# A change to a kernel

A Trainium2 kernel in Tile. Each change is traced through the code before it is run; then its result is given, and at the end why.

## The inputs

From the reference program:

~~~python
kernel_name = 'mk_hybrid_d4_jaxref_r8_e2a317'
~~~

The reference program's inputs, by name, type and shape:

~~~text
L0_attn_a_x: float32 [4, 512, 128]
L0_attn_a_rms1_w: float32 [128]
L0_attn_a_rms2_w: float32 [128]
L0_attn_a_in_proj_w: float32 [512, 128]
L0_attn_a_conv_w: float32 [256, 4]
L0_attn_a_conv_b: float32 [256]
L0_attn_a_x_proj_w: float32 [40, 256]
L0_attn_a_dt_proj_w: float32 [256, 8]
L0_attn_a_dt_proj_b: float32 [256]
L0_attn_a_A_log: float32 [256, 16]
L0_attn_a_D_skip: float32 [256]
L0_attn_a_out_proj_w: float32 [128, 256]
L0_attn_a_fc1_w: float32 [256, 128]
L0_attn_a_fc1_b: float32 [256]
L0_attn_a_fc2_w: float32 [256, 256]
L0_attn_a_fc2_b: float32 [256]
L0_attn_a_fc3_w: float32 [128, 256]
L0_attn_a_fc3_b: float32 [128]
L0_attn_b_Wq: float32 [128, 128]
L0_attn_b_bq: float32 [128]
L0_attn_b_Wk: float32 [128, 128]
L0_attn_b_bk: float32 [128]
L0_attn_b_Wv: float32 [128, 128]
L0_attn_b_bv: float32 [128]
L0_attn_b_Wo: float32 [128, 128]
L0_attn_b_bo: float32 [128]
L0_ffn_weight: float32 [128, 128]
L0_ffn_alpha: float32 [1]
L0_ffn_bias: float32 [128]
L1_attn_a_Wq: float32 [128, 128]
L1_attn_a_Wk: float32 [128, 128]
L1_attn_a_Wv: float32 [128, 128]
L1_attn_a_Wo: float32 [128, 128]
L1_attn_a_bo: float32 [128]
L1_attn_b_Wq: float32 [16, 128, 64]
L1_attn_b_Wk: float32 [16, 128, 64]
L1_attn_b_Wv: float32 [16, 128, 64]
L1_attn_b_Wp: float32 [1024, 128]
L1_attn_b_bp: float32 [128]
L1_ffn_k0: bool [256, 512]
L1_ffn_k1: bool [512, 512]
L1_ffn_k2: bool [512, 128]
L1_ffn_s0: float32 []
L1_ffn_s1: float32 []
L1_ffn_s2: float32 []
L2_attn_a_WQ: float32 [128, 128]
L2_attn_a_WK: float32 [128, 128]
L2_attn_a_WV: float32 [128, 128]
L2_attn_b_Wq: float32 [128, 128]
L2_attn_b_bq: float32 [128]
L2_attn_b_Wk: float32 [128, 128]
L2_attn_b_bk: float32 [128]
L2_attn_b_Wv: float32 [128, 128]
L2_attn_b_bv: float32 [128]
L2_attn_b_Wo: float32 [128, 128]
L2_attn_b_bo: float32 [128]
L2_ffn_gate_w: float32 [128, 8]
L2_ffn_gate_b: float32 [8]
L2_ffn_w1: float32 [8, 128, 512]
L2_ffn_b1: float32 [8, 512]
L2_ffn_w2: float32 [8, 512, 128]
L2_ffn_b2: float32 [8, 128]
L3_attn_a_norm_w: float32 [128]
L3_attn_a_norm_b: float32 [128]
L3_attn_a_W_in: float32 [128, 512]
L3_attn_a_conv_w: float32 [256, 4]
L3_attn_a_conv_b: float32 [256]
L3_attn_a_x_proj_w: float32 [256, 33]
L3_attn_a_dt_w: float32 [256]
L3_attn_a_dt_b: float32 [256]
L3_attn_a_A_log: float32 [256, 16]
L3_attn_a_D: float32 [256]
L3_attn_a_W_out: float32 [256, 128]
L3_attn_b_Wq: float32 [128, 128]
L3_attn_b_bq: float32 [128]
L3_attn_b_Wk: float32 [128, 128]
L3_attn_b_bk: float32 [128]
L3_attn_b_Wv: float32 [128, 128]
L3_attn_b_bv: float32 [128]
L3_attn_b_W1: float32 [128, 128]
L3_attn_b_b1: float32 [128]
L3_attn_b_W2: float32 [128, 16]
L3_attn_b_b2: float32 [16]
L3_ffn_w_gate: int32 [384, 128]
L3_ffn_w_up: int32 [384, 128]
L3_ffn_w_down: int32 [128, 384]
~~~

## The kernel

This version passes the check below. Parts that the changes do not touch are left out, as marked.

~~~python
from contextlib import ExitStack
import heapq
import numpy as np
import concourse.bass as bass
import concourse.tile as tile
from concourse import mybir
from concourse._compat import with_exitstack
F32 = mybir.dt.float32
F32R = mybir.dt.float32r
BF16 = mybir.dt.bfloat16
I32 = mybir.dt.int32
U8 = mybir.dt.uint8
AF = mybir.ActivationFunctionType
ALU = mybir.AluOpType
AX = mybir.AxisListType
P = 128
NB = 4
T = 512
NC = 4
BIG = 1.0e30
SLOT = T + 4
ORDER = (
# ... lines 23 to 30 stand in the diff
    "L0a": dict(us=6, bc=(2, 2), dts=6, dA=4, hs=4, hc=8, t=(35, 75), per=58),
    "L3a": dict(us=4, bc=(2, 1), dts=4, dA=3, hs=3, hc=4, t=(35, 75), per=58),
}
PACKS = {
    "L0a_s": (("z", 256), ("fc1", 256)),
    "L0a_p": (
        ("xp", 512), ("u", 256), ("out", 256), ("fc2", 512), ("fc3", 256), ("fb3", 128), ("vec", 6), ("A", 32),
        ("rms", 2), ("fb", 4), ("xd", 16), ("dtw", 256), ("rsel", 128),
    ),
    "L0f": (("w", 128), ("bias", 128), ("alpha", 1)),
    "L0b_s": (("q", 512), ("k", 512), ("v", 128)),
    "L0b_p": (("qb", 4), ("kb", 4), ("vb", 128), ("o", 128), ("ob", 128), ("smask", 6)),
    "L1a_s": (("q", 128), ("k", 128), ("v", 128)),
    "L1a_p": (("o", 128), ("ob", 128), ("tri", 128), ("lower", 128), ("bmask", 512), ("hmask", 16)),
    "L1b_s": (("q", 1024), ("k", 1024), ("v", 1024)),
    "L1b_p": (("o", 1024), ("ob", 128), ("k2", 8), ("ones", 32)),
# ... lines 47 to 52 left out
    "L3a_p": (
        ("xp", 512), ("u", 256), ("out", 256), ("xd", 256), ("vec", 8), ("A", 32), ("nrm", 2), ("rsel", 128),
# ... lines 55 to 60 left out
    at, n = {}, 0
# ... lines 62 to 64 left out
        at[f] = n
        n += w
    return at, n
def cut(c):
    return slice(c * P, c * P + P)
class Wide:
    def __init__(self, tiles):
        self.tiles = tiles
# ... lines 73 to 77 left out
class Net:
    def __init__(self, ctx, tc, a):
        self.tc, self.nc, self.a = tc, tc.nc, a
        self.n, self.turn, self.layer = 0, {}, None
        def pool(name, bufs, **kw):
            return ctx.enter_context(tc.tile_pool(name=name, bufs=bufs, **kw))
        self.cp, self.sm = pool("cp", 1), pool("sm", 4)
        self.pp = pool("pp", 1, space=bass.MemoryType.PSUM)
# ... lines 86 to 103 left out
    def f(self, tag, bufs=2, dt=F32, cols=T):
        return self.wk.tile([P, cols], dt, tag=tag, name=self.nm(tag), bufs=bufs)[:]
    def fr(self, tag, bufs=2, cols=T):
        return self.f(tag, bufs, F32R, cols)
    def f4(self, tag, bufs=2):
        return self.f(tag, bufs).rearrange("p (c i) -> p c i", c=NC)
    def g(self, dt=F32, cols=T):
        n = self.nm("w")
        return self.wp.tile([P, cols], dt, tag=n, name=n, bufs=1)[:]
    def stage(self, dt=F32, cols=T):
        return self.cp.tile([P, T], dt, tag="stage", name=self.nm("stage"), bufs=3)[:, :cols]
    def small(self, shape, tag, dt=F32, bufs=3):
        return self.sm.tile(list(shape), dt, tag=tag, name=self.nm(tag), bufs=bufs)
    def psum(self, use="acc", shape=None):
        i = self.turn[self.layer, use] = self.turn.get((self.layer, use), -1) + 1
        turns = TURNS.get(self.layer, USES)[use]
        tag = turns[i % len(turns)]
        t = self.pp.tile([P, T], F32, tag=tag, name=self.nm(tag), bufs=BANKS[tag])
        if shape is None:
            return t[:]
        n = int(np.prod(shape))
        names = "abcd"[:len(shape)]
        return t[:, :n].rearrange(f"p ({' '.join(names)}) -> p {' '.join(names)}", **dict(zip(names, shape)))
# ... lines 127 to 148 left out
        at, _ = place(PACKS[name])
# ... lines 150 to 157 left out
        tiles = []
# ... lines 159 to 163 left out
    def wsplit(self, name, scale=None):
        hi, lo = [], []
        for s in self.blocks(name):
            if scale is not None:
                scale(s)
# ... lines 169 to 176 left out
    def acc(self, out, pairs):
# ... lines 178 to 194 left out
    def rsqrt(self, v, eps, n=NC):
# ... lines 196 to 199 left out
        t = self.small((P, n), f"rt{n}")
        nc.vector.tensor_scalar(y[:].bitcast(I32), ve[:].bitcast(I32), -0.5, float(0x5F3759DF), ALU.mult, ALU.add)
# ... lines 202 to 224 left out
    def to_fm(self, xt, use="acc"):
        tp = self.psum(use)
        for c in range(NC):
            self.nc.tensor.transpose(tp[:, cut(c)], xt[:, c, :], self.ident[:])
        return tp
    def split_fm(self, tp, pad=0, bufs=4):
        nc = self.nc
        hi, lo = (self.fr("xhl", bufs, pad + T) for _ in range(2))
# ... lines 233 to 235 left out
        nc.scalar.copy(hi[:, pad:], tp)
        nc.vector.tensor_tensor(lo[:, pad:], tp, hi[:, pad:].bitcast(F32), ALU.subtract)
# ... lines 238 to 245 left out
    def ln_fm(self, b, keep=0, bufs=4):
        xt, _, _ = self.ln(b, keep)
        return self.split_fm(self.to_fm(xt, "pre"), bufs=bufs)
# ... lines 249 to 254 left out
    def final(self, parts, use="acc"):
        po = self.psum(use, (NC, P))
        for c in range(NC):
            self.acc(po[:, c, :], [(lf(cut(c)), rhs) for lf, rhs in parts])
        return po
    def prep_L0f(self):
# ... lines 261 to 264 left out
        ab = self.small((P, 1), "l0f_abs", bufs=1)
        nc.vector.tensor_reduce(ab[:], wt, AX.X, ALU.add, apply_absolute_value=True)
        pd = self.psum()
        self.acc(pd[:, 0:1], [(self.ones[:], ab[:])])
        dl = self.small((P, 2), "l0f_d", bufs=1)
# ... lines 270 to 291 left out
    def prep_L1f(self):
# ... lines 293 to 314 left out
        s = self.small((P, 3), "l1f_s", bufs=1)
# ... lines 316 to 320 left out
    def L1f(self, b, w):
        return [(0, 1.5, self.L1f_(b, w))]
    def L1f_(self, b, w):
# ... lines 324 to 327 left out
        for m in range(4):
            ph = self.psum("mm")
            c = cut(m)
            self.acc(ph, [(w["w0"][:, c], hi), (w["w0"][:, c], lo)])
            t = self.f("t")
            nc.scalar.activation(t, ph, AF.Relu, scale=w["s"][:, 0:1])
# ... lines 334 to 338 left out
        for m in range(4):
            ph = self.psum("mm")
# ... lines 341 to 344 left out
            self.acc(ph, pairs)
            h1.append(self.f("h1", 4))
            nc.scalar.activation(h1[m], ph, AF.Relu, scale=w["s"][:, 1:2])
# ... lines 348 to 352 left out
    def prep_L3f(self):
        nc = self.nc
        w = {}
        s = float(np.float32(1.0 / 127.0))
# ... lines 357 to 376 left out
    def L3f(self, b, w):
        return [(0, 2.0, self.L3f_(b, w))]
    def L3f_(self, b, w):
# ... lines 380 to 383 left out
        for m in range(3):
            pg, pu = self.psum("mm"), self.psum("S")
            self.acc(pg, self.p3(w["gu"], cut(m), x))
            self.acc(pu, self.p3(w["gu"], cut(3 + m), x))
            t = self.f("h", 6)
            nc.scalar.activation(t, pg, AF.Tanh, scale=0.5)
# ... lines 390 to 395 left out
    def prep_mamba(self, pre, rms=None):
        nc = self.nc
        w = self.wplain(pre + "_p")
# ... lines 399 to 404 left out
        for t in self.blocks(pre + "_taps"):
# ... lines 406 to 412 left out
        cb = self.small((P, 2), pre + "cb", bufs=1)
        nc.vector.tensor_scalar(cb[:], w["vec"][:, 0:2], 0.5, None, ALU.mult)
        w["cb"] = cb
        def scale(s):
# ... lines 417 to 420 left out
        w.update(self.wsplit(pre + "_s", scale))
        yield
        an = w["A"]
# ... lines 424 to 426 left out
        tiles = []
# ... lines 428 to 433 left out
    def mamba_a(self, x, w, s):
        nc = self.nc
        n = s["bufs"]
        us, zs = s["us"], s["zs"] = [], []
        for h in range(2):
            pu = self.psum("mm")
# ... lines 440 to 443 left out
            cv, u = self.f("cv"), self.f("us", n["us"])
# ... lines 445 to 447 left out
            us.append(u)
            yield
        for h in range(2):
            pz = self.psum("mm")
            yield from self.slow(pz, self.p3(w["z"], cut(h), x, slice(3, 3 + T)))
            z = self.f("zs", n["us"])
            nc.scalar.activation(z, pz, AF.Tanh, scale=0.5)
# ... lines 455 to 462 left out
    def mamba_s(self, w, s):
        nc = self.nc
        us = s["us"]
        xp, xd, vec = w["xp"], w["xd"], w["vec"]
        a, m = [self.f("al") for _ in range(2)], [self.f("em") for _ in range(2)]
        if "dtw" in w:
            pr = self.psum("mm")
            self.acc(pr[:8], [(xd[:, 8 * kc:8 + 8 * kc], us[kc]) for kc in range(2)])
            dr = self.f("dr", 1)
            nc.scalar.copy(dr[:8], pr[:8])
            yield
            for h in range(2):
                pd = self.psum("mm")
                self.acc(pd, [(w["dtw"][:8, cut(h)], dr[:8])])
# ... lines 477 to 479 left out
        else:
            pd = self.psum("mm")
            yield from self.slow(pd, [(xd[:, cut(kc)], us[kc]) for kc in range(2)], 1)
            for h in range(2):
                for o, fn in ((a, AF.Identity), (m, AF.Abs)):
                    nc.scalar.activation(o[h], pd, fn, scale=vec[:, 6 + h:7 + h], bias=vec[:, 2 + h:3 + h])
                yield
        for k in range(2):
            pb = self.psum("mm")
            yield from self.slow(pb, [(xp[:, cut(2 * k + kc)], us[kc]) for kc in range(2)], 1)
            s[k] = self.f(f"bc{k}", s["bufs"]["bc"][k])
# ... lines 491 to 493 left out
        for h in range(2):
            nc.scalar.activation(m[h], m[h], AF.Exp, scale=-1.0)
# ... lines 496 to 500 left out
        for h in range(2):
# ... lines 502 to 505 left out
            nc.vector.tensor_tensor(a[h], dt[h], us[h], ALU.mult)
            yield
    def mamba_d(self, h, s):
        nc = self.nc
        for r in range(2):
            c, o = slice(64 * r, 64 * r + 64), slice(64 - 64 * r, 128 - 64 * r)
            for n in ("dt", "du"):
                v = s[n + "32"][h]
                d = self.fr(n + "s", s["bufs"]["dts"])
# ... lines 515 to 518 left out
    def mamba_b(self, half, w, s):
        nc = self.nc
        us, zs, Bb, Cb, n = s["us"], s["zs"], s[0], s[1], s["bufs"]
        for gg in range(4):
            mms = []
            for j in range(4):
# ... lines 525 to 527 left out
                pdt = self.psum("S")
                nc.tensor.matmul(pdt, sel, s["dt"][q], start=True, stop=True)
                dA = self.f("dA", n["dA"])
                nc.scalar.activation(dA, pdt, AF.Exp, scale=w["A"][:, g:g + 1])
                pdu = self.psum("S")
                nc.tensor.matmul(pdu, sel, s["du"][q], start=True, stop=True)
                nc.vector.tensor_tensor(pdu, pdu, Bb, ALU.mult)
                hs = self.f("hs", n["hs"])
                nc.vector.tensor_tensor_scan(hs, dA, pdu, 0.0, ALU.mult, ALU.add)
                hc = self.f("hc", n["hc"])
                nc.gpsimd.tensor_tensor(hc, hs, Cb, ALU.mult)
                mms.append(lambda j=j, hc=hc: nc.tensor.matmul(
                    py[32 * j:32 * j + 32, :], w["rsel"][:, 32 * gg:32 * gg + 32], hc,
# ... lines 541 to 544 left out
            if not gg:
                py = self.psum()
            self.together(mms)
            yield
        u = us[half]
        nc.vector.scalar_tensor_tensor(u, u, w["vec"][:, 4 + half:5 + half], py, ALU.mult, ALU.add)
        nc.vector.tensor_tensor(u, u, zs[half], ALU.mult)
        yield
    def mamba_o(self, w, s):
        return self.final([(lambda c, kc=kc: s["us"][kc][:, c], w["out"][:, cut(kc)]) for kc in range(2)])
    def mamba(self, w, s, first, last):
        t, n = s["bufs"]["t"], s["bufs"]["per"] / 35
        return [
            (0, 1.1, first), (t[0], 2.0, self.mamba_s(w, s)),
            (t[1] - 10, 2.0, self.mamba_d(0, s)), (t[1], n, self.mamba_b(0, w, s)),
            (t[1] + 17 * n - 10, 2.0, self.mamba_d(1, s)), (t[1] + 17.5 * n, n, self.mamba_b(1, w, s)),
            (t[1] + 35 * n, 3.0, last),
        ]
    def prep_L0a(self):
        return self.prep_mamba("L0a", True)
    def L0a(self, b, w):
        s = {"bufs": MAMBA["L0a"]}
        return self.mamba(w, s, self.L0a_a(b, w, s), self.L0a_b(b, w, s))
    def L0a_a(self, b, w, s):
# ... lines 569 to 578 left out
        x = self.split_fm(self.to_fm(xs, "mm"), 3)
        yield
        yield from self.mamba_a(x, w, s)
    def L0a_b(self, b, w, s):
# ... lines 583 to 595 left out
        x2s = self.split_fm(self.to_fm(x2))
        yield
        h1 = []
        for m in range(2):
            ph = self.psum()
            self.acc(ph, self.p3(w["fc1"], cut(m), x2s))
# ... lines 602 to 605 left out
        for m in range(2):
            ph = self.psum()
            self.acc(ph, [(w["fc2"][:, cut(2 * kc + m)], h1[kc]) for kc in range(2)])
# ... lines 609 to 615 left out
    def prep_L3a(self):
        return self.prep_mamba("L3a")
    def L3a(self, b, w):
        s = {"bufs": MAMBA["L3a"]}
        return self.mamba(w, s, self.L3a_a(b, w, s), self.L3a_b(b, w, s))
    def L3a_a(self, b, w, s):
# ... lines 622 to 629 left out
        tp = self.to_fm(xs, "mm")
        t = self.f("cv")
        nc.scalar.activation(t, tp, AF.Identity, scale=w["nrm"][:, 0:1], bias=w["nrm"][:, 1:2])
# ... lines 633 to 638 left out
    def prep_att8(self, pre):
        w = self.wsplit(pre + "_s")
        yield
        w.update(self.wplain(pre + "_p"))
        yield
        return w
    def strips(self, w, n, hg, x):
        nc = self.nc
        pq = self.psum("pre")
        self.acc(pq, self.p3(w[n], cut(hg), x))
        t = self.f("t")
        nc.scalar.activation(t, pq, AF.Identity, bias=w[n + "b"][:, hg:hg + 1])
# ... lines 651 to 656 left out
    def values(self, w, x, bufs=8):
        nc = self.nc
        out = []
        for c in range(NC):
            v = self.f("vp", bufs).rearrange("p (h d) -> p h d", h=16)
            nc.gpsimd.memset(v, 0.0)
            nc.gpsimd.memset(v[:, :, 8:9], 1.0)
            pv = self.psum("pre")
            self.acc(pv[:, :P], self.p3t(w["v"], slice(0, P), x, cut(c)))
            i = pv[:, :P].rearrange("p (h d) -> p h d", h=16)
# ... lines 667 to 671 left out
        return out
    def heads_tm(self, o, v, r):
        self.nc.vector.tensor_tensor(
            o.rearrange("p c (h d) -> p c h d", d=8), v[:, :, :, 0:8],
            r.unsqueeze(3).broadcast_to(list(r.shape) + [8]), ALU.mult,
        )
    def project(self, at, wo):
        af = self.f("af", 1)
        self.nc.scalar.copy(af, self.to_fm(at))
        return self.final([(lambda c: af[:, c], wo)])
    def att8(self, b, w, per, scale, causal):
        s = {}
        out = [(0, 4.0, self.att8_i(b, w, s)), (10 + 1.7 * per, per / 6, self.att8_v(w, s))]
        for hg in range(4):
            t = 10 + hg * per
            out += [
                (t, per / 3, self.att8_p(hg, w, s)), (t + 1.05 * per, per / 5, self.att8_s(hg, w, s, causal)),
                (t + 2.3 * per, per / 5, self.att8_t(b, hg, w, s, scale, causal)),
            ]
        return out
    def att8_i(self, b, w, s):
        s["x"] = self.ln_fm(b, 1)
        self.addb(b, w["ob"])
        yield
    def att8_v(self, w, s):
        s["vp"] = self.values(w, s["x"], 6)
        yield
    def att8_p(self, hg, w, s):
        nc = self.nc
        x = s["x"]
        k = self.strips(w, "k", hg, x)
        yield
        km = []
        for h in range(4):
            t = self.fr("km", 12)
            nc.gpsimd.tensor_scalar(t, k.bitcast(F32), w["smask"][:, 2 + h:3 + h], 1.0, ALU.mult, ALU.mult)
            km.append(t)
        yield
        s[hg] = km, self.strips(w, "q", hg, x)
        yield
    def att8_s(self, hg, w, s, causal):
        nc = self.nc
        km, q = s[hg]
        mt = self.mmt[hg % 2]
        for c in range(NC):
            n = P * (c + 1) if causal else T
            for h in range(4):
                o = self.psum("S")
                nc.tensor.matmul(o[:, :n], q[:, cut(c)], km[h][:, :n], start=True, stop=not causal)
                if causal:
                    nc.tensor.matmul(
                        o[:, n - P:n], self.mask["ident2"][:], self.mask["neg_ij"][:], start=False, stop=True
                    )
                nc.vector.tensor_reduce(mt[:, c, 32 * h + 24:32 * h + 25], o[:, :n], AX.X, ALU.max, negate=True)
            yield
        q2 = self.fr("q2")
        nc.vector.tensor_tensor(q2, q.bitcast(F32), self.to_fm(mt, "mx"), ALU.add)
        s[hg] = km, q2
        yield
    def att8_t(self, b, hg, w, s, scale, causal):
        nc = self.nc
        km, q2 = s.pop(hg)
        vp = s["vp"]
        for c in range(NC):
            i0 = c * P if causal else 0
            mms = []
            for h in range(4):
                o = self.psum("mm")
                nc.tensor.matmul(o[:, i0:], km[h][:, cut(c)], q2[:, i0:], start=True, stop=not causal)
                if causal:
                    nc.tensor.matmul(
                        o[:, i0:i0 + P], self.mask["ident2"][:], self.mask["neg_ji"][:], start=False, stop=True
                    )
                p = self.f("p", 8)
                nc.scalar.activation(p[:, i0:], o[:, i0:], AF.Exp, scale=scale)
                mms.append(lambda h=h, p=p: nc.tensor.matmul(
                    po[32 * h:32 * h + 32, i0:], vp[c][:, 4 * hg + h, :], p[:, i0:],
                    start=(c == 0), stop=(c == NC - 1),
                ))
            if not c:
                po = self.psum()
            self.together(mms)
            yield
        os = self.f4("os")
        nc.scalar.copy(os, po.rearrange("p (c i) -> p c i", c=NC))
        if hg == 0:
            s["at"] = self.f4("at", 1)
        v = self.to_fm(os, "tr").rearrange("p (c h d) -> p c h d", c=NC, h=4)
        r = self.small((P, NC, 4), "a8_r")
        nc.vector.reciprocal(r[:], v[:, :, :, 8])
        self.heads_tm(s["at"][:, :, 32 * hg:32 * hg + 32], v, r[:])
        yield
        if hg == 3:
            self.addp(b, self.project(s["at"], w["o"]))
            yield
    def prep_L0b(self):
        return self.prep_att8("L0b")
    def L0b(self, b, w):
        return self.att8(b, w, 14, 19.5 / 128.0, False)
    def prep_L2b(self):
        return self.prep_att8("L2b")
    def L2b(self, b, w):
        return self.att8(b, w, 12, float(1.0 / np.sqrt(np.float32(8.0))), True)
    def prep_L1a(self):
        w = self.wsplit("L1a_s")
        yield
        w.update(self.wplain("L1a_p"))
        yield
        return w
    def feature(self, w, x, tag):
        nc = self.nc
        pq = self.psum("mm")
        self.acc(pq, self.p3(w, slice(0, P), x))
        e = self.f("e")
        nc.vector.tensor_scalar(e, pq, 0.0, None, ALU.min)
        nc.scalar.activation(e, e, AF.Exp)
        q = self.f(tag)
        nc.vector.scalar_tensor_tensor(q, pq, 0.0, e, ALU.max, ALU.add)
        return q
    def L1a(self, b, w):
        s = {}
        return [(0, 4.0, self.L1a_a(b, w, s)), (30, 1.5, self.L1a_b(b, w, s))]
    def L1a_a(self, b, w, s):
        nc = self.nc
        x = self.ln_fm(b)
        self.addb(b, w["ob"])
        yield
        q = self.feature(w["q"], x, "q")
        k = self.feature(w["k"], x, "k")
        yield
        vp = self.values(w, x)
        yield
        kt = self.f4("kt")
        nc.scalar.copy(kt.rearrange("p c i -> p (c i)"), self.to_fm(k.rearrange("p (c i) -> p c i", c=NC)))
        pk = self.psum()
        self.acc(pk, [(w["lower"], k)])
        qk = self.f("qk", 1)
        nc.vector.tensor_tensor(qk, q, pk, ALU.mult)
        yield
        pz = self.psum("acc", (NC, 16))
        for c in range(NC):
            self.acc(pz[:, c, :], [(qk[:, cut(c)], w["hmask"])])
        z = self.small((P, NC, 16), "la_z")
        nc.vector.tensor_scalar(z[:], pz, 1e-6, None, ALU.add)
        nc.vector.reciprocal(z[:], z[:])
        s.update(q=q, k=k, vp=vp, kt=kt, z=z)
        yield
    def L1a_b(self, b, w, s):
        nc = self.nc
        q, k, vp, kt, z = (s[n] for n in ("q", "k", "vp", "kt", "z"))
        at = self.f4("at")
        sacc = self.psum()
        for c in range(NC):
            cs = cut(c)
            po = self.psum()
            if c:
                sb = self.f("sb")
                nc.vector.tensor_tensor(sb, sacc, w["bmask"], ALU.mult)
            if c < NC - 1:
                nc.tensor.matmul(
                    sacc, kt[:, c, :], vp[c].rearrange("p h d -> p (h d)"),
                    start=(c == 0), stop=(c == NC - 2), skip_group_check=True,
                )
            for hg in range(4):
                qz = self.f4("qz")
                nc.gpsimd.tensor_tensor(
                    qz, q[:, cs].unsqueeze(1).broadcast_to([P, 4, P]),
                    w["hmask"][:, 4 * hg:4 * hg + 4].unsqueeze(2).broadcast_to([P, 4, P]), ALU.mult,
                )
                pS = self.psum("mm")
                self.acc(pS, [(k[:, cs], qz.rearrange("p h i -> p (h i)"))])
# ... lines 843 to 847 left out
                o = po[:, cut(hg)]
                if c:
                    nc.tensor.matmul(o, sb[:, cut(hg)], q[:, cs], start=True, stop=False)
                for h in range(4):
                    nc.tensor.matmul(
                        po[32 * h:32 * h + 32, cut(hg)], vp[c][:, 4 * hg + h, :], p[:, h, :],
# ... lines 854 to 856 left out
            os = self.f4("os")
            nc.scalar.copy(os.rearrange("p g i -> p (g i)"), po)
            v = self.to_fm(os, "S").rearrange("p (c h d) -> p c h d", c=1, h=16)
# ... lines 860 to 863 left out
    def prep_L1b(self):
        nc = self.nc
        w = self.wsplit("L1b_s")
        yield
        w.update(self.wplain("L1b_p"))
        w["K2"] = []
        for h in range(8):
            t = self.g(F32R)
            r = slice(64, 128)
            nc.vector.tensor_copy(t[r, :], w["k2"][r, h:h + 1].broadcast_to([64, T]))
            w["K2"].append(t)
        yield
        return w
    def L1b(self, b, w):
        s = {}
        per = 12.5
        out = [(0, 4.0, self.L1b_i(b, w, s))]
        for pr in range(8):
            t = 10 + pr * per
            out += [
                (t, per / 3, self.L1b_p(pr, w, s)), (t + 1.05 * per, per / 3, self.L1b_s(pr, w, s)),
                (t + 2.3 * per, per / 5, self.L1b_t(b, pr, w, s)),
            ]
        return out
    def L1b_i(self, b, w, s):
        s["x"] = self.ln_fm(b, 1)
        self.addb(b, w["ob"])
        yield
    def L1b_p(self, pr, w, s):
        nc = self.nc
        lo, hi = slice(0, 64), slice(64, 128)
        x = s["x"]
# ... lines 896 to 908 stand in the diff
            r = slice(64 * i, 64 * i + 64)
            q1, k1, q2 = (self.fr(n, 6) for n in ("q1", "k1", "q2"))
            k2 = w["K2"][(2 * pr + i) % 8]
            nc.scalar.copy(q1[lo, :], pq[r, :])
            nc.gpsimd.tensor_scalar(q1[hi, :], q1[lo, :].bitcast(F32), 1.0, 1.0, ALU.mult, ALU.mult)
            nc.vector.tensor_tensor(q2[lo, :], pq[r, :], q1[lo, :].bitcast(F32), ALU.subtract)
            nc.scalar.copy(k1[lo, :], pk[r, :])
            nc.vector.tensor_tensor(k1[hi, :], pk[r, :], k1[lo, :].bitcast(F32), ALU.subtract)
            nc.gpsimd.tensor_scalar(k2[lo, :], k1[lo, :].bitcast(F32), 1.0, 1.0, ALU.mult, ALU.mult)
            out.append((q1, k1, q2, k2))
            yield
        s[pr] = out
    def L1b_s(self, pr, w, s):
        nc = self.nc
        hi = slice(64, 128)
        mt = self.mmt[pr % 2]
        for i, (q1, k1, q2, k2) in enumerate(s[pr]):
            o = K2ROWS[(2 * pr + i) % 8]
            for c in range(NC):
                pS = self.psum("S")
# ... lines 929 to 935 stand in the diff
    def L1b_t(self, b, pr, w, s):
        nc = self.nc
        V = s.pop(("V", pr))
        heads = s.pop(pr)
        sums = s["sum", pr] = [self.f("sum", 6) for _ in range(2)]
        for c in range(NC):
            mms = []
            for i, (q1, k1, q2, k2) in enumerate(heads):
                o = self.psum("mm")
                self.acc(o, [(k1[:, cut(c)], q1), (k2[:, cut(c)], q2)])
                p = self.f("p", 4) if c else sums[i]
                nc.scalar.activation(p, o, AF.Exp, scale=0.125)
                h = 64 * (2 * (pr % 2) + i)
# ... lines 949 to 953 left out
            if not c:
                po = self.psum()
            self.together(mms)
            yield
        os = self.f("os", 3)
        nc.scalar.copy(os, po)
        yield
# ... lines 961 to 967 stand in the diff
        ])
        rt = self.f4("rt", 1)
# ... lines 970 to 976 stand in the diff
            rb = self.f4("rb", 1)
            nc.scalar.copy(
                rb.rearrange("p c (h e) -> p c h e", h=2),
# ... lines 980 to 990 stand in the diff
        w = self.wsplit("L2a_s")
        yield
        return w
    def L2a(self, b, w):
        return [(0, 2.0, self.L2a_(b, w))]
    def L2a_(self, b, w):
        nc = self.nc
# ... lines 998 to 1001 left out
        for n in "qk":
            pq = self.psum()
            self.acc(pq, self.p3(w[n], slice(0, P), x))
            t = self.f(n)
            nc.scalar.copy(t, pq)
# ... lines 1007 to 1009 left out
        pv = self.psum("acc", (NC, P))
        for c in range(NC):
            self.acc(pv[:, c, :], self.p3t(w["v"], slice(0, P), x, cut(c)))
        V = self.f4("V")
        nc.scalar.copy(V, pv)
        yield
        scale = float(128.0 ** -0.5)
        for c in range(NC):
            n = P * (c + 1)
            pS = self.psum("mm")
# ... lines 1020 to 1026 left out
            nc.vector.tensor_scalar(m[:, 0:1], m[:, 0:1], -scale, None, ALU.mult)
            p = self.f("p")
            nc.scalar.activation(p[:, :n], t[:, :n], AF.Exp, scale=scale, bias=m[:, 0:1], accum_out=m[:, 1:2])
            nc.vector.reciprocal(m[:, 1:2], m[:, 1:2])
            tp = self.psum("S")
            for j in range(c + 1):
                nc.tensor.transpose(tp[:, cut(j)], p[:, cut(j)], self.ident[:])
            pt = self.f("pt")
            nc.scalar.copy(pt[:, :n], tp[:, :n])
            po = self.psum()
            self.acc(po[:, :P], [(pt[:, cut(j)], V[:, j, :]) for j in range(c + 1)])
            nc.vector.scalar_tensor_tensor(X[:, c, :], po[:, :P], m[:, 1:2], X[:, c, :], ALU.mult, ALU.add)
            yield
    def prep_L2f(self):
        w = self.wplain("L2f_p")
        yield
        w.update(self.wsplit("L2f_s"))
        yield
        return w
    def L2f(self, b, w):
        s = {}
        return [(0, 5.0, self.L2f_a(b, w, s)), (25, 2.1, self.L2f_b(b, w, s))]
    def L2f_a(self, b, w, s):
        nc = self.nc
        x = s["x"] = self.ln_fm(b, 1)
        yield
        pg = self.psum("S", (NC, 8))
        for c in range(NC):
            self.acc(pg[:, c, :], self.p3t(w["g"], slice(0, 8), x, cut(c)))
        l = self.small((P, NC, 8), "g_l")
        nc.vector.tensor_tensor(l[:], pg, w["gb"].unsqueeze(1).broadcast_to([P, NC, 8]), ALU.add)
        m = self.small((P, NC), "g_m")
        nc.vector.tensor_reduce(m[:], l[:], AX.X, ALU.max)
        nc.vector.tensor_tensor(l[:], l[:], m[:].unsqueeze(2).broadcast_to([P, NC, 8]), ALU.subtract)
        nc.scalar.activation(l[:], l[:], AF.Exp)
        nc.vector.tensor_reduce(m[:], l[:], AX.X, ALU.add)
        nc.vector.reciprocal(m[:], m[:])
        nc.vector.tensor_tensor(l[:], l[:], m[:].unsqueeze(2).broadcast_to([P, NC, 8]), ALU.mult)
        yield
        gt, ge = (self.f("rank", cols=256).rearrange("p (c a e) -> p c a e", c=NC, a=8) for _ in range(2))
        tl = w["tril8"].rearrange("p (a e) -> p a e", a=8)
        for c in range(NC):
            o = l[:, c, :].unsqueeze(1).broadcast_to([P, 8, 8])
            t = l[:, c, :].unsqueeze(2).broadcast_to([P, 8, 8])
            nc.vector.tensor_tensor(gt[:, c], o, t, ALU.is_gt)
            nc.vector.tensor_tensor(ge[:, c], o, t, ALU.is_ge)
            nc.vector.tensor_tensor(ge[:, c], ge[:, c], tl, ALU.mult)
        nc.vector.tensor_tensor(gt, gt, ge, ALU.max)
        mk = s["mk"] = self.small((P, NC, 8), "g_mk")
        nc.vector.tensor_reduce(mk[:], gt, AX.X, ALU.add)
        nc.vector.tensor_scalar(mk[:], mk[:], 1.5, None, ALU.is_lt)
        yield
        tp = self.psum()
        for c in range(NC):
            nc.tensor.transpose(tp[:8, cut(c)], mk[:, c, :], self.ident[:])
        mf = self.f("t")
        nc.scalar.copy(mf[:8], tp[:8])
        self.addp(b, self.final([(lambda c: mf[:8, c], w["b2"][:8])]))
        yield
    def L2f_b(self, b, w, s):
        nc = self.nc
        X = self.X[b]
        x, mk = s["x"], s["mk"]
        for e in range(8):
            h = []
            for fc in range(4):
                ph = self.psum("mm")
                self.acc(ph, self.p3(w["w1"], cut(4 * e + fc), x))
                h.append(self.f("h", 5))
                nc.scalar.activation(h[fc], ph, AF.Relu, bias=w["b1"][:, 4 * e + fc:4 * e + fc + 1])
                if fc % 2:
                    yield
            po = self.final([(lambda c, fc=fc: h[fc][:, c], w["w2"][:, cut(4 * e + fc)]) for fc in range(4)])
            t = self.f4("t")
            nc.vector.tensor_tensor(t, po, mk[:, :, e:e + 1].broadcast_to([P, NC, P]), ALU.mult)
            nc.gpsimd.tensor_tensor(X, X, t, ALU.add)
            yield
    def prep_L3b(self):
        w = self.wsplit("L3b_s")
        yield
        w.update(self.wplain("L3b_p"))
        w.update(self.wround("L3b_r"))
        w["qn"] = []
        for k in range(2):
            t = self.g(F32R)
            self.nc.gpsimd.memset(t.bitcast(F32), 0.0)
            w["qn"].append(t)
        yield
        return w
    def L3b(self, b, w):
        s = {}
        return [(0, 5.0, self.L3b_a(b, w, s)), (45, 2.0, self.L3b_b(b, w, s))]
    def L3b_a(self, b, w, s):
        nc = self.nc
        x = self.ln_fm(b)
        yield
        pj = []
        st = self.small((16, 2, 6), "d_st")
        mv = self.small((16, 2, 2), "d_mv")
        ts = []
        for i, n in enumerate("qk"):
            pq = self.psum()
            self.acc(pq, self.p3(w[n], slice(0, P), x))
            ts.append(self.f("t"))
            nc.scalar.activation(ts[i], pq, AF.Identity, bias=w["vec"][:, i:i + 1])
        yield
        t1 = []
        for i in range(2):
            tv = ts[i].rearrange("p (b l) -> p l b", l=16)
            p1 = self.psum("acc", (4, 16, 8))
            for hq in range(4):
                r = slice(32 * hq, 32 * hq + 32)
                for l in range(16):
                    nc.tensor.matmul(p1[r, :, l, :], tv[r, l, :], self.ident[r, r], start=True, stop=True)
# ... lines 1141 to 1143 left out
        vp = s["vp"] = self.values(w, x, 8)
# ... lines 1145 to 1150 left out
        for i in range(2):
            p2 = self.psum("acc", (4, 4, 32))
# ... lines 1153 to 1157 left out
        for i, n in enumerate("qk"):
            ph = self.psum()
            self.acc(ph, [(w["w1"], x2[i])])
# ... lines 1161 to 1163 left out
            self.acc(pp[:16], [(w["w2"], g)])
# ... lines 1165 to 1170 left out
        self.acc(pm[:, :P], [(self.ones[:], vc[:, c, :]) for c in range(NC)])
# ... lines 1172 to 1191 left out
        tq = self.psum("acc", (2, NC, 16))
# ... lines 1193 to 1195 left out
        qk = s["qk"] = self.small((P, 2, NC, 16), "d_qk", bufs=3)
        nc.scalar.copy(qk[:], tq)
        pks = self.psum()
        self.acc(pks[:, :16], [(self.ones[:], qk[:, 1, c, :]) for c in range(NC)])
# ... lines 1200 to 1204 left out
    def L3b_b(self, b, w, s):
        nc = self.nc
        X = self.X[b]
        vp, qs, qk, ks, nk = (s[n] for n in ("vp", "qs", "qk", "ks", "nk"))
        at = self.f4("t")
        for hg in range(4):
            rr = [[None] * 4 for _ in range(NC)]
            for h in range(4):
                hd = 4 * hg + h
                pb = self.psum("mm" if h % 2 else "S")
                nc.tensor.matmul(pb, w["sel3"][:, cut(hd)], qs, start=True, stop=True)
                qb = self.f("qb", 3)
                nc.scalar.copy(qb, pb)
                for c in range(NC):
                    r = rr[c][h] = self.f("r", 20)
                    if c == 3:
                        nc.scalar.activation(r, pb, AF.Relu, bias=nk[:, c, hd:hd + 1])
                    else:
                        nc.vector.tensor_scalar(r, qb, qk[:, 1, c, hd:hd + 1], 0.0, ALU.subtract, ALU.max)
                yield
            po = self.psum()
            for c in range(NC):
                self.together([
                    lambda h=h: nc.tensor.matmul(
                        po[32 * h:32 * h + 32, :], vp[c][:, 4 * hg + h, :], rr[c][h],
                        start=(c == 0), stop=(c == NC - 1),
                    )
                    for h in range(4)
                ])
            os = self.f4("os")
            nc.scalar.copy(os, po.rearrange("p (c i) -> p c i", c=NC))
            v = self.to_fm(os).rearrange("p (c h d) -> p c h d", c=NC, h=4)
            r, t = self.small((P, NC, 4), "a8_r"), self.small((P, NC, 4), "d_t")
            hs = slice(4 * hg, 4 * hg + 4)
            nc.vector.tensor_scalar(t[:], qk[:, 0, :, hs], -float(T), None, ALU.mult)
            nc.vector.tensor_tensor(t[:], t[:], ks[:, hs].unsqueeze(1).broadcast_to([P, NC, 4]), ALU.add)
            nc.vector.scalar_tensor_tensor(r[:], v[:, :, :, 8], 2.0, t[:], ALU.mult, ALU.add)
            nc.vector.tensor_scalar(r[:], r[:], 1e-4, 0.5, ALU.max, ALU.mult)
            nc.vector.reciprocal(r[:], r[:])
            self.heads_tm(at[:, :, 32 * hg:32 * hg + 32], v, r[:])
            yield
        nc.gpsimd.tensor_tensor(X, X, at, ALU.add)
        yield
SPANS = {
    "L0a": (60, 165), "L0f": (7, 6), "L0b": (60, 100), "L1a": (33, 65), "L1f": (16, 16), "L1b": (105, 145),
    "L2a": (13, 16), "L2f": (52, 78), "L2b": (52, 90), "L3a": (70, 140), "L3f": (9, 10), "L3b": (42, 90),
}
ALONE = ()
EARLY = {"L3a": (70, 60)}
def starts(order, nb):
    S = []
    for i, n in enumerate(order):
        row = []
        per, span = SPANS[n]
        if i:
            per0, span0 = SPANS[order[i - 1]]
            if n in EARLY:
                per0, span0 = EARLY[n]
        if order[i + 1:] and order[i + 1] in EARLY:
            per, span = EARLY[order[i + 1]]
        for b in range(nb):
            t = 0
            if b:
                t = row[-1] + per
            elif i and n not in EARLY:
                t = S[-1][-1] + per0
            if i:
                t = max(t, S[-1][b] + span0)
            row.append(t)
        S.append(row)
    return S
@with_exitstack
def tile_net(ctx: ExitStack, tc: tile.TileContext, a, out, order=ORDER, nb=NB):
# ... lines 1278 to 1286 left out
    S = starts(order, nb)
# ... lines 1288 to 1293 left out
    def pool(n, i):
        st = ExitStack()
        side = "right" if ORDER.index(order[i]) % 2 else "left"
        return st, st.enter_context(tc.tile_pool(name=f"{n}{i}", bufs=1, reuse_waits="tile", side=side))
# ... lines 1298 to 1303 left out
    def layer(i, b):
# ... lines 1305 to 1314 left out
        for t, dt, g in items:
            add(S[i][b] + t, dt, i, counted(g, (i, b)))
# ... lines 1317 to 1322 left out
    def run(i, gen):
        net.layer = order[i]
# ... lines 1325 to 1331 left out
    for i, n in enumerate(order):
        for b in range(nb):
            add(S[i][b], 1.0, i, layer(i, b))
    for b in range(nb):
        add(S[-1][b] + SPANS[order[-1]][1] + 20, 1.0, len(order) - 1, store(b))
# ... lines 1337 to 1347 left out
def layout(i):
    f4 = np.float32
# ... lines 1350 to 1383 left out
    d["L0a_s"] = dict(z=win[:, 256:], fc1=np.asarray(i[p + "fc1_w"]).T)
    d["L0a_p"] = dict(
# ... lines 1386 to 1388 left out
        vec=col(i[p + "conv_b"], i[p + "dt_proj_b"], i[p + "D_skip"]), A=al(i[p + "A_log"]),
# ... lines 1390 to 1393 left out
    d["L0f"] = dict(w=np.asarray(i[p + "weight"]).T, bias=rows(i[p + "bias"], P), alpha=rows(i[p + "alpha"], 1))
# ... lines 1395 to 1403 left out
    for n, p in (("L0b", "L0_attn_b_"), ("L2b", "L2_attn_b_")):
        d[n + "_s"] = dict(
            q=strips(np.asarray(i[p + "Wq"]).T), k=strips(np.asarray(i[p + "Wk"]).T), v=np.asarray(i[p + "Wv"]).T
        )
        d[n + "_p"] = dict(
# ... lines 1409 to 1414 left out
    d["L1a_p"] = dict(
# ... lines 1416 to 1420 left out
    d["L1b_s"] = {n: np.asarray(i[p + "W" + n]).transpose(1, 0, 2).reshape(P, 1024) for n in "qkv"}
    k2 = np.zeros((P, 8))
    k2[K2ROWS, range(8)] = 1
    d["L1b_p"] = dict(
# ... lines 1425 to 1436 left out
    d["L2f_s"] = dict(w1=np.asarray(i[p + "w1"]).transpose(1, 0, 2).reshape(P, 4096), g=i[p + "gate_w"])
    d["L2f_p"] = dict(
# ... lines 1439 to 1446 left out
    d["L3a_s"] = dict(z=win[:, 256:])
    d["L3a_p"] = dict(
        xp=np.concatenate([kc(rep(xp[:, 1:17]), 2), kc(rep(xp[:, 17:33]), 2)], 1),
        xd=kc(np.concatenate([xp[:, 0:1]] * P, 1), 2), u=win[:, :256], out=kc(i[p + "W_out"], 2),
        vec=col(i[p + "conv_b"], i[p + "dt_b"], i[p + "D"], i[p + "dt_w"]), A=al(i[p + "A_log"]),
# ... lines 1452 to 1455 left out
    d["L3b_p"] = dict(
# ... lines 1457 to 1462 left out
    d["L3b_r"] = dict(sel3=s3.reshape(P, 2048))
# ... lines 1464 to 1467 left out
        at, n = place(fields)
# ... lines 1469 to 1476 left out
_OUTS = [((4, 512, 128), "float32")]
# ... lines 1478 to 1491 left out
~~~

## The check

Each version is built for the chip and then run in the instruction-level simulator with its race detector on. The run must end, and the outputs must be finite and agree with the reference within bounds. A version can fail by a data race, a semaphore race, a deadlock, NaN or inf, wrong values, a read of memory that it has not written, or a refusal by the build. The simulator fills memory that was never written with NaN and refuses most reads of bytes that still belong to an earlier tile. Tile gives a tile its slot at its first write; tiles of one tag take their slots in the order in which the code first writes them, while other ready work may be reordered; a deadlock over slots is found when the kernel is built.

## Change 1, to the kernel above

~~~diff
--- before.py
+++ after.py
@@ -23,8 +23,8 @@
     "L0a", "L0f", "L0b", "L0f", "L1a", "L1f", "L1b", "L1f",
     "L2a", "L2f", "L2b", "L2f", "L3a", "L3f", "L3b", "L3f",
 )
-BANKS = {"A":3,"B":3,"E":2}
-USES = {"S":"A","mm":"B","acc":"E","pre":"E","mx":"E","tr":"E"}
+BANKS = {"A":2,"C":1,"B":2,"D":1,"E":1,"G":1}
+USES = {"S":"AAC","mm":"BBD","acc":"E","pre":"G","mx":"A","tr":"A"}
 TURNS = {}
 K2ROWS = (89, 90, 91, 92, 121, 122, 123, 124)
 MAMBA = {
@@ -896,13 +896,13 @@
         if pr % 2 == 0:
             V = s["V", pr] = s["V", pr + 1] = [self.f("V", 8, cols=256) for _ in range(NC)]
             for c in range(NC):
-                pv = self.psum("S")
+                pv = self.psum("pre")
                 self.acc(pv[:, :256], self.p3t(w["v"], slice(128 * pr, 128 * pr + 256), x, cut(c)))
                 nc.scalar.copy(V[c], pv[:, :256])
         yield
-        pq = self.psum("S")
+        pq = self.psum("pre")
         self.acc(pq, self.p3(w["q"], cut(pr), x))
-        pk = self.psum("S")
+        pk = self.psum("pre")
         self.acc(pk, self.p3(w["k"], cut(pr), x))
         out = []
         for i in range(2):
@@ -929,7 +929,7 @@
                 nc.tensor.matmul(pS, q1[:, cut(c)], k1, start=True, stop=True)
                 nc.vector.tensor_reduce(mt[:, c, o:o + 1], pS, AX.X, ALU.max, negate=True)
             yield
-        tp = self.to_fm(mt, "S")
+        tp = self.to_fm(mt, "mx")
         for q1, k1, q2, k2 in s[pr]:
             nc.scalar.copy(q2[hi, :], tp[hi, :])
         yield
@@ -961,7 +961,7 @@
         s["os", pr] = os
         if pr % 2 == 0:
             return
-        rs = self.psum()
+        rs = self.psum("tr")
         self.together([
             lambda h=h, p=p: nc.tensor.matmul(rs[32 * h:32 * h + 32, :], w["ones"], p, start=True, stop=True)
             for h, p in enumerate(s.pop(("sum", pr - 1)) + s.pop(("sum", pr)))
@@ -970,7 +970,7 @@
         nc.scalar.copy(rt.rearrange("p c i -> p (c i)"), rs)
         yield
         rc = self.small((P, NC, 4), "b_rc")
-        nc.vector.reciprocal(rc[:], self.to_fm(rt).rearrange("p (c h d) -> p c h d", c=NC, h=4)[:, :, :, 0])
+        nc.vector.reciprocal(rc[:], self.to_fm(rt, "tr").rearrange("p (c h d) -> p c h d", c=NC, h=4)[:, :, :, 0])
         yield
         ons = []
         for k in range(2):
@@ -980,11 +980,11 @@
                 rc[:, :, 2 * k:2 * k + 2].unsqueeze(3).broadcast_to([P, NC, 2, 64]),
             )
             on = self.f("on")
-            nc.vector.tensor_tensor(on, s.pop(("os", pr - 1 + k)), self.to_fm(rb), ALU.mult)
+            nc.vector.tensor_tensor(on, s.pop(("os", pr - 1 + k)), self.to_fm(rb, "tr"), ALU.mult)
             ons.append(on)
             yield
         self.addp(b, self.final(
-            [(lambda c, k=k: ons[k][:, c], w["o"][:, cut(pr - 1 + k)]) for k in range(2)]
+            [(lambda c, k=k: ons[k][:, c], w["o"][:, cut(pr - 1 + k)]) for k in range(2)], "tr"
         ))
         yield
     def prep_L2a(self):
~~~

### Trace

1. The diff, hunk by hunk.
 - `BANKS`/`USES`: PSUM tags go from A:3, B:3, E:2 to A:2, C:1, B:2, D:1, E:1, G:1. "S" rotates A, A, C. "mm" rotates B, B, D. "acc" is E with one slot. "pre" is G with one slot. "mx" and "tr" use A. `TURNS = {}` is unchanged.
 - `L1b_p`: pv, pq and pk move from "S" (A) to "pre" (G).
 - `L1b_s`: the transpose of mt moves from "S" to "mx" (A).
 - `L1b_t`: rs, the transposes of rt and rb, and the last `final` move from "acc" (E) to "tr" (A).

2. Space. Every tile is `[P, T]` F32, 512 × 4 = 2048 bytes, which is one bank. Old total: 3+3+2 = 8. New total: 2+1+2+1+1+1 = 8. The Trainium skill's PSUM page gives 8 banks of 2 KiB per partition, so the pool fits. Each tag that `USES` names (A, B, C, D, E, G) has an entry in `BANKS`, so no lookup fails.

3. Rotation. `turns = TURNS.get(self.layer, USES)[use]` falls back to `USES` for every layer, and `tag = turns[i % len(turns)]`. For "S": i=0 gives A, 1 gives A, 2 gives C, 3 gives A. For "acc" the string is "E", so every call gives E, now with `bufs=1`. A second E tile gets its slot only after every access to the first is done. The question is therefore whether any code holds two "acc" tiles live at once.

4. `L1b_p` on G. At even pr the loop makes four pv tiles in turn; each is read by `nc.scalar.copy(V[c], pv[:, :256])` before the next is needed. Then pq and pk are both "pre". pq is written by `self.acc(pq, ...)`, and pk's first write waits until pq is released. Does pq's release depend on pk? For i=0, pq is read by `nc.scalar.copy(q1[lo, :], pq[r, :])` and the q2 subtract. For i=1 the same reads use rows 64..127. These reads need q1 and q2 slots, six each, and q1 and q2 carry no data from pk. k1 does take data from pk, but it is a separate tag. ScalarE code order is q1(0), k1(0), q1(1), k1(1): q1(1) stands behind k1(0), which needs pk, which needs pq released by q1(1). That closes only if the order on ScalarE is fixed. Ready work may be reordered, so q1(1) can be placed before k1(0). The six slots of q1 and q2 are recycled by earlier pairs whose readers in `L1b_s` and `L1b_t` need A, B, C, D and E. No cycle is certain here.

5. `L1b_s` and `L1b_t`. The "mx" transpose fills all four column blocks of one A tile, and the two scalar copies read `tp[hi, :]`. In `L1b_t`, rs is written in four 32-row strips and copied to rt, and the transpose of rt is read by the reciprocal. Each rb transpose is consumed by the `on` multiply, and the `final` tile is consumed by `addp`. Each "tr" tile is read without needing a later "tr" tile, so two A slots suffice for this chain.

6. Ordinary "acc" users with one E slot. `att8_t`: po is allocated at c=0, accumulates to c=3, and is read by `nc.scalar.copy(os, ...)`. `project` comes afterwards: its `to_fm(at)` E tile is copied to af, and then `final` takes E. That is serial. `mamba_b`: py spans gg=0..3 and is read by `scalar_tensor_tensor`, while its inputs pdt and pdu are on "S". `L1a_a`: the k transpose is copied to kt, pk is read for qk, and pz is read for z, one after another. These close.

7. `L1a_b`, by contrast, has `sacc = self.psum()` before the loop and `po = self.psum()` in every trip. Both are "acc", hence E. The slots are taken at first write. Trip c=0: `if c` is false, so no sb. `if c < NC - 1` is true, so `nc.tensor.matmul(sacc, kt[:, c, :], ..., start=(c == 0), ...)` writes sacc first and takes the only E slot. Then the hg loop writes `po[32 * h:32 * h + 32, cut(hg)]`, po0's first write, which needs an E slot.

8. When is sacc released? It is read by `nc.vector.tensor_tensor(sb, sacc, w["bmask"], ALU.mult)` at c=1, 2 and 3, and written by matmuls at c=0, 1 and 2. The last access is the sb multiply at c=3. So po0 cannot be placed before that multiply is done.

9. Can the c=3 multiply be hoisted ahead of po0? `sb = self.f("sb")` uses the default `bufs=2`. Tiles sb1, sb2 and sb3 come at c=1, 2, 3. sb1 and sb2 can be written after their sacc updates, but sb3 needs sb1's slot. sb1 is released only after `nc.tensor.matmul(o, sb[:, cut(hg)], q[:, cs], start=True, stop=False)` at c=1, for hg=0..3, where `o = po[:, cut(hg)]` is po1.

10. po1 is an E tile too, first written after po0. The cycle is: po0 waits for sacc's release; that release waits for sb3; sb3 waits for sb1's release; sb1 waits for the po1 matmuls; po1 waits for E, behind po0. Reordering cannot break it, since each edge is either a slot or a data edge. In the old version E had two slots: sacc held one and the po tiles passed through the other, so this hunk opens the cycle.

11. Could a left-out line rescue it? Lines 843 to 847 and 854 to 856 lie inside the hg loop, after sacc's write and around po's use; neither can give sacc another tag, since both `psum()` calls are printed. `TURNS` is printed as empty, and no printed line fills it.

12. Remaining places. `L2a_` uses E serially in its printed lines. Parts of `L3b_a` are left out and no guess is made. Slot waits order every reuse of a bank, and no race or unwritten read is seen.

13. Weighing. The fault of steps 7 to 10 needs no special schedule: layer L1a is in `ORDER` and runs for every batch. A slot cycle is found while the kernel is built, before any number is produced. The pq/pk wait of step 4 is weaker and only possible. The forecast is a deadlock over tag E between sacc and po in `L1a_b`.

Verdict before the run: it deadlocks (chance of passing: 4 in 100).

### Result

The version deadlocked.

~~~text
DeadlockException: Deadlock detected!
Tile d_var_7989_26596 (needed by I-26597, InstMemset from kernel.py::1181) is waiting for a slot of tag 'd_var' of pool 'sm' (bufs=3); all of that tag's slots are held by d_var_7534_24843, d_var_7651_25328, d_var_7820_25962.
Tile vp_2376_6986 (needed by I-6987, InstMemset from kernel.py::662) is waiting for a slot of tag 'vp' of pool 'k4' (bufs=8); all of that tag's slots are held by vp_2219_6442, vp_2221_6450, vp_2223_6458, vp_2225_6466, vp_2278_6644, vp_2280_6652, vp_2282_6660, vp_2284_6668.
Tile stage_2674_8038 (needed by I-8039, InstDMACopy from kernel.py::128) is waiting for a slot of tag 'stage' of pool 'cp' (bufs=3); all of that tag's slots are held by stage_2665_8020, stage_2668_8026, stage_2671_8032.
Tile E_2236_6498 (needed by I-6506, InstMatmult from kernel.py::852) is waiting for a slot of tag 'E' of pool 'pp' (bufs=1); all of that tag's slots are held by E_2235_6497.
Tile p_2258_6575 (needed by I-6576, InstTensorTensor from kernel.py::844) is waiting for a slot of tag 'p' of pool 'k4' (bufs=3); all of that tag's slots are held by p_2239_6504, p_2242_6514, p_2245_6524.
Tile D_2270_6613 (needed by I-6614, InstMatmult from kernel.py::180) is waiting for a slot of tag 'D' of pool 'pp' (bufs=1); all of that tag's slots are held by D_2257_6573.
Tile sb_2314_6771 (needed by I-6772, InstTensorTensor from kernel.py::829) is waiting for a slot of tag 'sb' of pool 'k4' (bufs=2); all of that tag's slots are held by sb_2268_6608, sb_2296_6707.
Tile qz_2297_6710 (needed by I-6711, InstTensorTensor from kernel.py::837) is waiting for a slot of tag 'qz' of pool 'k4' (bufs=2); all of that tag's slots are held by qz_2269_6611, qz_2286_6676.
Tile G_2379_6997 (needed by I-6998, InstMatmult from kernel.py::180) is waiting for a slot of tag 'G' of pool 'pp' (bufs=1); all of that tag's slots are held by G_2377_6989.
If the tiles on a line above must be live at the same time, raise bufs= for their tag or give some of them another tag.
[cut]
~~~

## Trying a fix

Steps 7 to 10 found this. `E_2235` is `sacc`, holding the single `E` slot; `E_2236` is the first `po`. `sb_2268` and `sb_2296` hold both `sb` slots while `sb_2314` waits. `sacc` needs a bank that `po` never uses; `A` has two slots.

~~~diff
--- before.py
+++ after.py
@@ -821,5 +821,5 @@
         q, k, vp, kt, z = (s[n] for n in ("q", "k", "vp", "kt", "z"))
         at = self.f4("at")
-        sacc = self.psum()
+        sacc = self.psum("tr")
         for c in range(NC):
             cs = cut(c)
~~~

With `sacc` on `A`, each `po` takes `E` after its predecessor is copied to `os`, so the cycle opens. The total stays eight banks. While `sacc` lives, `L1a` transposes on `S` pass through the other `A` slot or `C`. Tag `G` would be worse: the next batch's `pre` tiles would wait, and `E` tiles behind them. The remaining risk is a hidden later fault, such as the one-slot `pq`/`pk` pair in `L1b_p`. Chance of passing: 77 in 100.

The patched version passed the check.

The run confirms that taking `sacc` off `E` opens the cycle. The patched version passed, though it was not run on a chip. The patch cures the fault and adds no order between `sacc` and `po`. It gives up one `A` slot to `sacc` through most of `L1a_b`, so `S` tiles there have less room to overlap. The warning about tag `G` was not run.

## Why change 1 failed

The deciding rule is that a tile holds its slot until its last access, while tiles of one tag take slots in code order. The order comes from the stated check; the message shows `sacc` still holding the slot. The kernel before the change had `"E":2`: one slot for `sacc`, and one through which each `po` passed.

On a chip. The build stops while the instructions are being ordered, so no program exists and nothing reaches a chip.

The trace in hindsight. The forecast was right. Steps 7 to 10 decided it: one E slot, `sacc` live until the c=3 multiply, and `bufs=2` on `sb` blocking the way out.

Step 4's doubt about `pq` and `pk` on the single G slot did not come true: the patched version keeps both there and passed. Step 5 reasoned about its own chain alone, though `S` tiles share `A`; the patched version keeps those tiles on `A` and was built and run with them. Step 12 left parts of `L3b_a` open, and the pass shows no fault there. The `d_var` and `stage` waits are not explained by the chain of steps 7 to 10 alone, but the build no longer stops on them.

To carry over. When a change cuts the slots of a tag, list the tiles of that tag that are live together, and check whether any access that must come before a held slot is released needs, through data or through another limited tag, a later tile of the same tag that has no slot left.
